# A change to a kernel

A Trainium2 kernel in Tile. Each change is traced through the code before it is run; then its result is given, and at the end why.

## The inputs

The reference program's inputs, by name, type and shape:

~~~text
x: float32 [4, 56, 56, 96]
L0_conv_norm_w: float32 [96]
L0_conv_norm_b: float32 [96]
L0_conv_in_w: float32 [384, 96]
L0_conv_out_w: float32 [96, 192]
L0_conv_ssm_dtw: float32 [4, 192, 12]
L0_conv_ssm_dtb: float32 [4, 192]
L0_conv_ssm_xw: float32 [4, 44, 192]
L0_conv_ssm_Alog: float32 [4, 192, 16]
L0_conv_ssm_D: float32 [4, 192]
L0_conv_dir_w: float32 [4]
L0_conv_norm2_w: float32 [96]
L0_conv_norm2_b: float32 [96]
L0_conv_ffn_w1: float32 [384, 96]
L0_conv_ffn_b1: float32 [384]
L0_conv_ffn_w2: float32 [96, 384]
L0_conv_ffn_b2: float32 [96]
L1_conv_dw_w: float32 [96, 1, 3, 3]
L1_conv_dw_b: float32 [96]
L1_conv_bn1_g: float32 [96]
L1_conv_bn1_b: float32 [96]
L1_conv_bn1_m: float32 [96]
L1_conv_bn1_v: float32 [96]
L1_conv_pw_w: float32 [96, 96]
L1_conv_pw_b: float32 [96]
L1_conv_bn2_g: float32 [96]
L1_conv_bn2_b: float32 [96]
L1_conv_bn2_m: float32 [96]
L1_conv_bn2_v: float32 [96]
L1_conv_ln_g: float32 [96]
L1_conv_ln_b: float32 [96]
L1_conv_in_proj_w: float32 [384, 96]
L1_conv_conv_w: float32 [192, 1, 3, 3]
L1_conv_conv_b: float32 [192]
L1_conv_x_proj_w: float32 [4, 38, 192]
L1_conv_dt_w: float32 [4, 192, 6]
L1_conv_dt_b: float32 [4, 192]
L1_conv_A_logs: float32 [768, 16]
L1_conv_Ds: float32 [768]
L1_conv_out_norm_g: float32 [192]
L1_conv_out_norm_b: float32 [192]
L1_conv_out_proj_w: float32 [96, 192]
L1_conv_fus_w: float32 [96, 192]
L1_conv_fus_b: float32 [96]
L1_conv_fus_ln_g: float32 [96]
L1_conv_fus_ln_b: float32 [96]
L2_attn_Wqkv: float32 [96, 288]
L2_attn_bqkv: float32 [288]
L2_attn_Wff: float32 [96, 96]
L2_attn_bff: float32 [96]
L2_ffn_W1: float32 [384, 96]
L2_ffn_b1: float32 [384]
L2_ffn_W2: float32 [96, 384]
L2_ffn_b2: float32 [96]
L3_attn_Wqkv: float32 [96, 288]
L3_attn_bqkv: float32 [288]
L3_attn_Wff: float32 [96, 96]
L3_attn_bff: float32 [96]
L3_ffn_W1: float32 [384, 96]
L3_ffn_b1: float32 [384]
L3_ffn_W2: float32 [96, 384]
L3_ffn_b2: float32 [96]
~~~

## The kernel

This version passes the check below. Parts that the changes do not touch are left out, as marked.

~~~python
from contextlib import ExitStack
from itertools import chain, cycle
import numpy as np
import concourse.bass as bass
import concourse.tile as tile
from concourse import mybir
from concourse._compat import with_exitstack
from concourse.masks import make_identity
F32 = mybir.dt.float32
F16 = mybir.dt.float16
BF16 = mybir.dt.bfloat16
F8 = mybir.dt.float8e5
AF = mybir.ActivationFunctionType
ALU = mybir.AluOpType
AX = mybir.AxisListType
NB = 4
HS = 56
L = HS * HS
C = 96
DI = 192
NS = 16
NE = 2
NG = 3
NQ = 4
NT = 112
CW = 448
CR = CW // HS
NCW = L // CW
CS = 448
TOKENS = slice(1, CS + 1)
NCS = L // CS
RANK = (12, 6)
NW, LATE_NW = 13, 20
NWIN = 3
OWN = (3, 4)
OWN_TAIL = (3,)
SPARE = (1.2, 3.0)
ACT_LIMIT, PE_LIMIT = 4.3, 6.0
SOFTPLUS = 2
BANKS, LATE_BANKS = 2, 4
DEPTH, LATE_DEPTH = 3, 6
ORDER = (((0, 0), (0, 1), (1, 0), (1, 1)), ((0, 1), (1, 0), (1, 1), (0, 0)))
WD = NE * 128 + NE * C + NE + NE * NQ * NG
class Cols:
    def __init__(self, rows):
        self.rows, self.parts, self.at, self.n = rows, [], {}, 0
    def add(self, name, a):
        a = np.asarray(a)
        a = a.reshape(a.shape[0], -1)
        if a.shape[0] < self.rows:
            a = np.concatenate([a, np.zeros((self.rows - a.shape[0], a.shape[1]), a.dtype)], 0)
        self.at[name] = (self.n, a.shape[1])
        self.parts.append(a)
        self.n += a.shape[1]
    def array(self):
        return np.ascontiguousarray(np.concatenate(self.parts, 1))
def _in_blocks(w):
    u, z = w[..., :DI], w[..., DI:]
    return np.concatenate([u[..., :128], z[..., :128], u[..., 128:], z[..., 128:]], -1)
def lay_out(i):
    i = {k: np.asarray(v) for k, v in i.items()}
    c96, c128, w96, w128, q96, q128 = Cols(C), Cols(128), Cols(C), Cols(128), Cols(C), Cols(128)
    p0, p1 = "L0_conv_", "L1_conv_"
    for n in ("norm_w", "norm_b", "norm2_w", "norm2_b", "ffn_b2"):
        c96.add("0" + n, i[p0 + n][:, None])
    for n in (
        "dw_b bn1_g bn1_b bn1_m bn1_v pw_b bn2_g bn2_b bn2_m bn2_v ln_g ln_b fus_b fus_ln_g fus_ln_b"
    ).split():
        c96.add("1" + n, i[p1 + n][:, None])
    c96.add("1dw_w", i[p1 + "dw_w"].reshape(C, 9))
    for l in "23":
        c96.add(l + "bq", i[f"L{l}_attn_bqkv"][:C, None])
# ... lines 73 to 75 left out
    scan = (
        (i[p0 + "ssm_xw"], i[p0 + "ssm_dtw"], i[p0 + "ssm_dtb"], i[p0 + "ssm_Alog"], i[p0 + "ssm_D"]),
        (
            i[p1 + "x_proj_w"],
            i[p1 + "dt_w"],
            i[p1 + "dt_b"],
            i[p1 + "A_logs"].reshape(4, DI, NS),
            i[p1 + "Ds"].reshape(4, DI),
        ),
    )
    wd = np.zeros((2, 4, 128, WD), np.float32)
    for l, (xw, dw, db, al, dd) in enumerate(scan):
        r = RANK[l]
        for k in range(4):
# ... lines 90 to 95 left out
            wt[32 : 32 + r] = dw[k].T
            bias = np.zeros((128, NE), np.float32)
            bias[:C] = db[k].reshape(NE, C).T
            a = al[k].reshape(NE, NG, 32, 4, NQ).transpose(3, 2, 0, 4, 1).reshape(128, -1)
            wd[l, k] = np.concatenate([m.reshape(128, -1), wt, bias, a], 1)
        c128.add(f"{l}D", dd.T.reshape(NE, C, 4).swapaxes(0, 1))
    c128.add("0dir", np.broadcast_to(i[p0 + "dir_w"], (128, 4)))
    c128.add("0b1", i[p0 + "ffn_b1"].reshape(3, 128).T)
    for n, v in (
        ("1conv_b", i[p1 + "conv_b"][:, None]),
        ("1conv_w", i[p1 + "conv_w"].reshape(DI, 9)),
        ("1g", i[p1 + "out_norm_g"][:, None]),
        ("1b", i[p1 + "out_norm_b"][:, None]),
    ):
        c128.add(n + "a", v[:128])
        c128.add(n + "b", v[128:])
    w96.add("0in", _in_blocks(i[p0 + "in_w"].T))
    w96.add("1in", _in_blocks(i[p1 + "in_proj_w"].T))
    w96.add("0w1", i[p0 + "ffn_w1"].T)
    w96.add("1pw", i[p1 + "pw_w"])
    f = i[p1 + "fus_w"].T
    w96.add("1fa", f[:C])
    w96.add("1fb", f[C:])
    w96.add("1out", i[p1 + "out_proj_w"])
    w = i[p0 + "out_w"].T
    w128.add("0outa", w[:128])
# ... lines 122 to 131 left out
    arrays.update({k: v.array() for k, v in cols.items()})
    return arrays, {k: v.at for k, v in cols.items()}
class Net:
    def __init__(self, ctx, tc, aps, at, out):
        self.tc, self.nc, self.aps, self.at, self.out = tc, tc.nc, aps, at, out
        pool = lambda name, **kw: ctx.enter_context(tc.tile_pool(name=name, **kw))
        self.const = pool("const", bufs=1)
        self.big = pool("big", bufs=1)
        self.psum = pool("psum", bufs=1, space=bass.MemoryType.PSUM)
        self.dram = pool("dram", bufs=1, space=bass.MemoryType.DRAM)
        self.nw, self.depth, self.banks, self.ring = NW, DEPTH, BANKS, None
# ... lines 143 to 146 left out
        self.held, self.lend, self.live, self.g = 0, 0, [], {}
        self.backlog, self.limit, self.paced = [0.0, 0.0], ACT_LIMIT, False
        self.U = [self.big.tile([C, L], F32, name=f"U{e}") for e in range(NE)]
        self.Y = [self.big.tile([C, L], F32, name=f"Y{e}") for e in range(NE)]
        self.wp = pool("work", bufs=2)
        self.scan_pool = ExitStack()
        self.sp = self.scan_pool.enter_context(tc.tile_pool(name="scan", bufs=2))
        self.pool = pool
        d = lambda name, *shape: [self.dram.tile(list(shape), F32, name=f"{name}{i}") for i in range(NB)]
        self.xd, self.xrd = d("x", C, L), d("xr", C, L)
        self.ud, self.zd, self.yd, self.md = d("u", DI, L), d("z", DI, L), d("y", DI, L), d("m", DI, L)
    def late(self):
        self.scan_pool.close()
        self.wp = self.pool("late", bufs=2)
        self.nw, self.depth, self.banks = LATE_NW, LATE_DEPTH, LATE_BANKS
        tags = (("ps", BANKS), ("da0", 1), ("da1", 1), ("da2", 1), ("pp", 1), ("b", 1), ("y", 1))
        self.ring = cycle([t for t in tags for _ in range(t[1])])
    def ps(self):
        tag, bufs = next(self.ring) if self.ring else ("ps", BANKS)
        return self.psum.tile([128, 512], F32, tag=tag, name=tag, bufs=bufs)
    def w(self, rows=128):
        return self.wp.tile([128, CW], F32, tag="w", name="w", bufs=self.nw)[:rows]
    def par(self, group, name):
        a, n = self.at[group][name]
        return self.tiles[group][:, a : a + n]
    def fold(self, name, w, g=None):
        nc = self.nc
        n = w.shape[1]
        o = self.const.tile([C, n], F32, name=name)
        if g is not None:
            nc.vector.tensor_scalar_mul(o, w, g)
            w = o
        ps = self.ps()
        nc.tensor.matmul(ps[:C, :n], self.avg96, w, start=True, stop=True)
        nc.vector.tensor_tensor(o, w, ps[:C, :n], ALU.subtract)
        return o
    def fold_bias(self, name, w, b, extra=None):
        nc = self.nc
        o = self.const.tile([128, 3], F32, name=name)
        ps = self.ps()
        for m in range(3):
            nc.tensor.matmul(ps[:, m : m + 1], w[:, 128 * m : 128 * m + 128], b, start=True, stop=True)
        if extra is None:
            nc.vector.tensor_copy(o, ps[:, :3])
        else:
            nc.vector.tensor_tensor(o, ps[:, :3], extra, ALU.add)
        return o
    def small(self, name, rows, cols, *terms):
        nc = self.nc
        o = self.const.tile([rows, cols], F32, name=name)
        ps = self.ps()
        for i, (a, b) in enumerate(terms):
            nc.tensor.matmul(ps[:rows, :cols], a, b, start=i == 0, stop=i == len(terms) - 1)
        nc.vector.tensor_copy(o, ps[:rows, :cols])
        return o
    def setup(self):
        nc, tc, const = self.nc, self.tc, self.const
        par = self.par
        self.tiles = {}
        for g in ("c96", "c128", "w128"):
            t = const.tile(list(self.aps[g].shape), F32, name=g)
            nc.scalar.dma_start(t, self.aps[g])
            self.tiles[g] = t
        self.qkv = const.tile([C + 1, 2, 3 * C], F32, name="qkv")
        for n in range(2):
            nc.scalar.dma_start(self.qkv[C : C + 1, n, :], self.aps["bqkv"][n : n + 1, :])
        self.ident = const.tile([128, 128], F32, name="ident")
        make_identity(nc, self.ident)
        self.four = const.tile([128, 32], F32, name="four")
        nc.vector.tensor_reduce(self.four, self.ident.rearrange("p (s d) -> p d s", s=4), AX.X, ALU.add)
        self.avg96 = const.tile([C, C], F32, name="avg96")
        nc.vector.memset(self.avg96, 1.0 / C)
        self.cen96 = const.tile([C, C], F32, name="cen96")
        nc.vector.tensor_tensor(self.cen96, self.ident[:C, :C], self.avg96, ALU.subtract)
        self.avg192 = const.tile([128, 1], F32, name="avg192")
        nc.vector.memset(self.avg192, 1.0 / DI)
        self.neg192 = const.tile([128, 128], F32, name="neg192")
        nc.vector.memset(self.neg192, -1.0 / DI)
        self.cen192 = const.tile([128, 128], F32, name="cen192")
        nc.vector.tensor_tensor(self.cen192, self.ident, self.neg192, ALU.add)
        self.power = const.tile([128, 4], F32, name="power")
        nc.vector.memset(self.power, -0.5)
        self.eps = {}
        for e in (1e-5, 1e-6):
            self.eps[e] = const.tile([128, 1], F32, name=f"eps{int(1e6 * e + 0.5)}")
            nc.vector.memset(self.eps[e], e)
        self.mask = const.tile([C, 6, 16], F32, name="mask")
# ... lines 234 to 242 left out
        w = const.tile([128, 4], F32, name="wts")
        m = const.tile([128, 1], F32, name="wmax")
# ... lines 245 to 251 left out
        self.cscale = const.tile([128, 4], F32, name="cscale")
# ... lines 253 to 255 left out
        for l in range(2):
            dv = par("c128", f"{l}D")[:C].rearrange("p (e k) -> p e k", e=NE)
            s = const.tile([C, NE], F32, name=f"dsum{l}")
            if l == 0:
                dw = const.tile([C, NE, 4], F32, name="dw")
# ... lines 261 to 263 left out
            g = const.tile([C, NE, C], F32, name=f"skip{l}")
# ... lines 265 to 268 left out
        for n, bias in (("bn1", "1dw_b"), ("bn2", "1pw_b")):
            s = const.tile([C, 1], F32, name=n + "s")
            t = const.tile([C, 1], F32, name=n + "t")
# ... lines 272 to 279 left out
        self.w1q = const.tile([C, 2, 3, 128], F8, name="w1q")
        self.w2q = const.tile([128, 2, 3, C], F8, name="w2q")
        self.b1q = const.tile([128, 2, 3], F32, name="b1q")
        self.b2q = const.tile([C, 2], F32, name="b2q")
        with tc.tile_pool(name="stage", bufs=1) as st:
            self.sel = const.tile([128, NQ, 128], BF16, name="sel")
            parts = st.tile([128, 128], F32, name="parts")
# ... lines 287 to 293 left out
            t = st.tile([C, 2, 3, 128], F32, name="q96")
            nc.scalar.dma_start(t.rearrange("p l m f -> p (l m f)"), self.aps["q96"])
            nc.vector.tensor_copy(self.w1q, t, saturate=False)
            t = st.tile([128, 2, 3, C], F32, name="q128")
            nc.scalar.dma_start(t.rearrange("p l m f -> p (l m f)"), self.aps["q128"])
            nc.vector.tensor_copy(self.w2q, t, saturate=False)
            for n, l in enumerate("23"):
                t = st.tile([128, 3], F8, name="b1s")
                nc.vector.tensor_copy(t, par("c128", l + "b1"), saturate=False)
                nc.vector.tensor_copy(self.b1q[:, n, :], t)
                t = st.tile([C, 1], F8, name="b2s")
                nc.vector.tensor_copy(t, par("c96", l + "b2"), saturate=False)
                nc.vector.tensor_copy(self.b2q[:, n : n + 1], t)
            t = st.tile(list(self.aps["w96"].shape), F32, name="w96")
# ... lines 308 to 320 left out
            self.wff = const.tile([C, 2, C], F32, name="wff")
            self.wqt = const.tile([C, 2, C], F32, name="wqt")
            for n, l in enumerate("23"):
                f = st.tile([C, 3 * C], F32, name="qkvf")
# ... lines 325 to 333 left out
            t = st.tile([C, C], F32, name="pws")
# ... lines 335 to 340 left out
            for n, s in (("a", slice(0, 128)), ("b", slice(128, DI))):
                rows = s.stop - s.start
                y = self.small("wy" + n, rows, C, (out[:, s], par("w96", "1fb")))
                for l, p in ((self.wyg, "1g"), (self.wyb, "1b")):
                    t = const.tile([rows, C], F32, name="w" + p + n)
                    nc.vector.tensor_scalar_mul(t, y, par("c128", p + n)[:rows])
                    l.append(t)
    def in_order(self, a, orient, lo, n):
        a = a.rearrange("p (h w) -> p w h" if orient else "p (h w) -> p h w", w=HS)
        return a[:, lo // HS : (lo + n) // HS, :]
    def pp(self):
        return self.psum.tile([128, 512], F32, tag="pp", name="pp", bufs=1)[:, :CS]
    def project_step(self, ch, e):
        if e == 0:
            ch.ps = self.pp()
        self.nc.tensor.matmul(
            ch.ps.rearrange("p (a b) -> p a b", b=HS), ch.par.wx[:, e],
            self.in_order(self.U[e], ch.orient, ch.c * CS, CS), start=e == 0, stop=e == NE - 1,
        )
    def parameters(self, ch):
        nc, sp = self.nc, self.sp
        if ch.step == 0:
            self.p = p = Step()
            wd = sp.tile([128, WD], F32, name="wd")
# ... lines 365 to 371 left out
            p.na = sp.tile([128, NE, NQ, NG], F32, name="na")
            p.carry = sp.tile([128, NE, NQ, NG], F32, name="carry")
        ch.par = self.p
    def inputs(self, ch):
        if ch.first:
            assert (ch.l, ch.i) in self.ready
            for n in range(NCS)[:: -1 if ch.rev else 1]:
                a = slice(n * CS, (n + 1) * CS)
                for e in range(NE):
                    self.nc.sync.dma_start(self.U[e][:, a], self.ud[ch.i][C * e : C * e + C, a])
    def rows(self, ch):
        nc, sp, p = self.nc, self.sp, ch.par
        if ch.step == 0:
            na = p.na.rearrange("p e q g -> p (e q g)")
            nc.scalar.activation(na, p.alog, AF.Exp)
            nc.scalar.mul(na, na, -1.0)
        ch.cf = sp.tile([128, CS], F32, name="cf")
        if ch.l == 0:
            nc.scalar.activation(ch.cf, ch.ps, AF.Copy, scale=self.cscale[:, ch.k : ch.k + 1])
        else:
            nc.scalar.copy(ch.cf, ch.ps)
    def step_sizes(self, ch):
        nc = self.nc
        ch.cd = self.dram.tile([2 * NS, CS], F32, tag="cd", name="cd", bufs=3)
        nc.sync.dma_start(ch.cd, ch.cf[: 2 * NS])
        ch.pd = [self.step_size(ch, 0, self.pp())]
    def step_size(self, ch, e, ps):
        rows = slice(32, 32 + RANK[ch.l])
        self.nc.tensor.matmul(ps[:C], ch.par.wt[rows, C * e : C * e + C], ch.cf[rows], start=True, stop=True)
        return ps[:C]
    def step_size_ahead(self, ch):
        if self.held < BANKS:
            ch.pd.append(self.step_size(ch, 1, self.ps()[:, :CS]))
    def softplus(self, ch):
        for e in range(NE):
            if e == len(ch.pd):
                ch.pd.append(self.step_size(ch, e, self.pp()))
            dt = self.sp.tile([C, CS], F32, name="dtc")
            self.nc.scalar.activation(dt, ch.pd[e], AF.Softplus, bias=ch.par.dtb[:, e : e + 1])
            ch.dtc.append(dt)
    def times_u(self, ch, e):
        du = self.sp.tile([C, CS], F32, name="duc")
        self.nc.gpsimd.tensor_tensor(
            du.rearrange("p (a b) -> p a b", b=HS),
            ch.dtc[e].rearrange("p (a b) -> p a b", b=HS),
            self.in_order(self.U[e], ch.orient, ch.c * CS, CS),
            ALU.mult,
        )
        ch.duc.append(du)
    def park(self, l, t):
        d = self.dram.tile([C, CS], F32, tag="dd", name="dd", bufs=8)
        self.nc.sync.dma_start(d, t)
        l.append(d)
    def spread(self, l, d, name):
        t = self.sp.tile([128, NG, CS], F32, name=name)
        for s in range(4):
            self.nc.sync.dma_start(t[32 * s : 32 * s + 32], d.rearrange("(g d) t -> d g t", d=32))
        l.append(t)
    def fetch(self, ch, q):
        t = self.sp.tile([128, 2, CS], F32, name="cb", bufs=6)
        rows = ch.cd.rearrange("(k n) t -> n k t", k=2)
        for s in range(4):
            self.nc.sync.dma_start(t[32 * s : 32 * s + 32], rows[q + 4 * s].partition_broadcast(32))
        ch.cb.append(t)
    def prepare(self, ch, follow, r):
        if r == 0:
            self.spread(ch.du, ch.dud[1], "du")
            self.spread(ch.dt, ch.dtd[1], "dt")
            self.fetch(ch, 3)
        if follow is None:
            return
        if r == 0:
            self.rows(follow)
        elif r == 1:
            self.step_sizes(follow)
            self.split(follow, 0)
        elif r == 2:
            self.softplus(follow)
            self.split(follow, 1)
        elif r == 3:
            self.times_u(follow, 0)
            for e in range(NE):
                self.park(follow.dtd, follow.dtc[e])
        elif r == 4:
            self.times_u(follow, 1)
            self.park(follow.dud, follow.duc[0])
            self.spread(follow.dt, follow.dtd[0], "dt")
        elif r == 5:
            self.park(follow.dud, follow.duc[1])
            self.spread(follow.du, follow.dud[0], "du")
        if r > 4:
            self.fetch(follow, r - 5)
    def prepare_ahead(self, far, r):
        if far is not None:
            if r == 2:
                self.parameters(far)
            elif r == 5:
                self.inputs(far)
            elif r > 5:
                self.project_step(far, r - 6)
    def spread_b(self, ch, q):
        ps = self.psum.tile([128, 512], F32, tag="b", name="b", bufs=1)[:, :CS]
        self.nc.tensor.matmul(ps, self.sel[:, q], self.upper(ch.cf), start=True, stop=True)
        return ps
    def upper(self, x):
        return x.bitcast(BF16).rearrange("p (t h) -> p t h", h=2)[:, :, 1]
    def split(self, ch, n):
        x = ch.cf[64 + 32 * n :]
        self.nc.gpsimd.tensor_tensor(x, x, self.upper(x), ALU.subtract)
    def scans(self):
        nc, sp = self.nc, self.sp
        chunks = []
        for l in range(2):
            for i in range(NB):
                for n, (orient, rev) in enumerate(ORDER[l]):
                    for step in range(NCS):
                        ch = Step()
                        ch.l, ch.i, ch.orient, ch.rev, ch.step = l, i, orient, rev, step
                        ch.k = 2 * orient + rev if l == 0 else orient + 2 * rev
                        ch.c = NCS - 1 - step if rev else step
                        ch.n, ch.first = n, n == 0 and step == 0
                        ch.skip = n == 0
                        ch.last = n == 3 and step == NCS - 1
                        for n_ in ("dt", "du", "cb", "dtc", "duc", "dtd", "dud"):
                            setattr(ch, n_, [])
                        chunks.append(ch)
        first, second = chunks[:2]
        self.held = 0
        self.parameters(first)
        self.inputs(first)
        self.project_step(first, 0)
        self.project_step(first, 1)
        for r in range(8):
            self.prepare(Step(), first, r) if r else self.rows(first)
        self.parameters(second)
        self.project_step(second, 0)
        self.project_step(second, 1)
        rounds = [(ch, e, q) for ch in chunks for e in range(NE) for q in range(NQ)]
        nexts = dict(zip(chunks, chunks[1:]))
        afters = dict(zip(chunks, chunks[2:]))
        da = [self.psum.tile([128, 512], F32, name=f"da{g}")[:, : CS + 2] for g in range(NG)]
        for t in da:
            nc.vector.memset(t, 0.0)
        def decay(n, g):
            ch, e, q = rounds[n]
            nc.scalar.activation(da[g][:, TOKENS], ch.dt[e][:, g], AF.Exp, scale=ch.par.na[:, e, q, g : g + 1])
        def begin(n):
            ch, e, q = rounds[n]
            b = self.spread_b(ch, q)
            v = sp.tile([128, NG, CS + 2], F32, name="v", bufs=3)
            ahead = NQ * e + q not in (OWN_TAIL if ch.l and ch.i else OWN)
            if ahead:
                nc.gpsimd.tensor_tensor(v[:, 2, TOKENS], ch.du[e][:, 2], ch.cb[q][:, 1], ALU.mult)
            if ch.step:
                at = CS + 1 if ch.rev else 0
                nc.scalar.copy(v[:, :, at : at + 1], ch.par.carry[:, e, q].unsqueeze(2))
            return b, v, ahead
        nxt = begin(0)
        for g in range(NG):
            decay(0, g)
        late = []
        for n, (ch, e, q) in enumerate(rounds):
            r = NQ * e + q
            c = 1 if ch.step else 0
            way = slice(CS + c, 0, -1) if ch.rev else slice(1 - c, CS + 1)
            end = 1 if ch.rev else CS
            b, v, ahead = nxt
            for g in range(2 if ahead else 3):
                nc.vector.tensor_tensor(v[:, g, TOKENS], ch.du[e][:, g], b, ALU.mult)
            more = n + 1 < len(rounds)
            if more:
                nxt = begin(n + 1)
            ended = None
            if len(late) == 2:
                ended = late.pop(0)
                self.add_up(*ended)
            self.prepare(ch, nexts.get(ch), r)
            self.half_round()
            self.spend((0.6, 0, 3.8, 0, 0, 0, 0, 0)[r], (0, 1.3, 0, 0, 0, 0, 1.3, 1.3)[r] + 1.3 * (r % NQ == 2))
            self.limit = ACT_LIMIT if r >= SOFTPLUS else 0.5 + 0.95 * 2 * (SOFTPLUS - r)
            yield "C", n, r
            self.prepare_ahead(afters.get(ch), r)
            for g in range(NG):
                if g == 2:
                    self.half_round()
                    if ended and ended[2] == NQ - 1:
                        self.spend(0.6, 0)
                        self.keep_sums(*ended[:3])
                    if r < SOFTPLUS:
                        self.limit -= 0.95
                    yield "F", n, r
                    if r == 1 and ch in nexts:
                        self.step_size_ahead(nexts[ch])
                nc.vector.tensor_tensor_scan(
                    v[:, g, way], da[g][:, way], v[:, g, way], 0.0, ALU.mult, ALU.add
                )
                if g == 2 and ch.step < NCS - 1:
                    nc.scalar.copy(ch.par.carry[:, e, q].unsqueeze(2), v[:, :, end : end + 1])
                if more:
                    decay(n + 1, g)
            hc = sp.tile([128, NG, CS], F32, name="hc")
            nc.gpsimd.tensor_tensor(hc, v[:, :, TOKENS], ch.cb[q][:, 0].unsqueeze(1).to_broadcast([128, NG, CS]), ALU.mult)
            late.append((ch, e, q, hc))
        for ended in late:
            self.add_up(*ended)
        self.keep_sums(ch, e, q)
        yield "C", len(rounds), 0
    def add_up(self, ch, e, q, hc):
        nc = self.nc
        if q == 0:
            self.y = self.psum.tile([128, 512], F32, tag="y", name="y", bufs=1)[:, :CS]
            o = self.y[:C].rearrange("p (a b) -> p a b", b=HS)
            a, w = (self.U[e], self.skip[ch.l][:, e]) if ch.skip else (self.Y[e], self.ident[:C, :C])
            nc.tensor.matmul(o, w, self.in_order(a, ch.orient, ch.c * CS, CS), start=True, stop=False)
        for n, g in enumerate((0, 1, 2, 2)):
            nc.tensor.matmul(
                self.y[32 * n : 32 * n + 32], self.four, hc[:, g], start=n == 3, stop=n == 3 or q == NQ - 1,
            )
    def keep_sums(self, ch, e, q):
        y = self.in_order(self.Y[e], ch.orient, ch.c * CS, CS)
        self.nc.scalar.copy(y, self.y[:C].rearrange("p (a b) -> p a b", b=HS))
        if ch.n < 3:
            return
        s = slice(ch.c * CS, (ch.c + 1) * CS) if ch.orient == 0 else slice(0, L)
        if ch.orient == 0 or ch.last:
            self.nc.sync.dma_start(self.yd[ch.i][C * e : C * e + C, s], self.Y[e][:, s])
        if e == NE - 1:
            self.kept = (ch.l, ch.i, ch.step + 1)
    def factor(self, *x):
        xc = self.ps()[:C, :CW]
        for n, t in enumerate(x):
            self.nc.tensor.matmul(xc, self.cen96, t, start=n == 0, stop=n == len(x) - 1)
        return xc
    def squares(self, xc):
        sq = self.w(xc.shape[0])
        self.nc.scalar.activation(sq, xc, AF.Square)
        return sq
    def spread_factor(self, eps, *terms):
        nc = self.nc
        ps = self.ps()
        blocks = [slice(q * NT, (q + 1) * NT) for q in range(4)]
        for q, b in enumerate(blocks):
            for n, (sq, avg) in enumerate(terms):
                nc.tensor.matmul(ps[:NT, q : q + 1], sq[:, b], avg, start=n == 0, stop=n == len(terms) - 1)
        yield "F0 a.3"
        rs = self.wp.tile([NT, 4], F32, name="rs", bufs=6)
        nc.scalar.activation(rs, ps[:NT, :4], AF.Identity, bias=self.eps[eps][:NT])
        nc.gpsimd.tensor_tensor(rs, rs, self.power[:NT], ALU.pow)
        yield "C1 p2.4"
        ps = self.ps()[:C, :CW]
        for q, b in enumerate(blocks):
            nc.tensor.matmul(
                ps[:, b], rs[:, q : q + 1].to_broadcast([NT, C]), self.ident[:NT, :NT], start=True, stop=True
            )
        return ps
    def normed(self, eps, x, held, out=None):
        xc = self.factor(x)
        yield "F0 a.5"
        sq = self.squares(xc)
        yield "C1 p1"
        f = yield from self.spread_factor(eps, (sq, self.avg96[:, :1]))
        yield f"C{held}"
        out = self.w(C) if out is None else out
        self.nc.vector.tensor_tensor(out, x, f, ALU.mult)
        return out
    def project(self, l, i, xr, s):
        nc = self.nc
        b = self.in_b[l]
        d = (self.ud, self.md)[l][i]
        yield "C2 p2.6"
        ps = []
        for m in (1, 2):
            ps.append(self.ps()[:, :CW])
            nc.tensor.matmul(ps[-1], self.in_w[l][:, 128 * m : 128 * m + 128], xr, start=True, stop=True)
        yield "C1 a3.8"
        t = [self.w(), self.w()]
        nc.scalar.activation(t[0], ps[0], AF.Silu, bias=b[:, 1:2])
        nc.scalar.activation(t[1][64:], ps[1][64:], AF.Silu, bias=b[64:, 2:3])
        yield "F1 a.6 p1.3"
        nc.scalar.activation(t[1][:64], ps[1][:64], AF.Identity, bias=b[:64, 2:3])
        p = self.ps()[:, :CW]
        nc.tensor.matmul(p, self.in_w[l][:, :128], xr, start=True, stop=True)
        yield "F0 a.6"
        nc.sync.dma_start(self.zd[i][:128, s], t[0])
        nc.sync.dma_start(self.zd[i][128:, s], t[1][64:])
        nc.sync.dma_start(d[128:, s], t[1][:64])
        t = self.w()
        nc.scalar.activation(t, p, AF.Identity, bias=b[:, 0:1])
        yield "C0"
        nc.sync.dma_start(d[:128, s], t)
    def get(self, d, rows, s):
        t = self.w(rows)
        self.nc.sync.dma_start(t, d[:, s])
        return t
    def diagonals(self, *weights):
        t = self.wp.tile([128, 9, 192], F32, name="dg", bufs=1)
        out, n = [], 0
        for w in weights:
            p = w.shape[0]
            d = t[:p, :, n : n + p]
            for tap in range(9):
                self.nc.gpsimd.tensor_scalar_mul(d[:, tap], self.ident[:p, :p], w[:, tap : tap + 1])
                yield "F0"
            out.append(d)
            n += p
        return out
    def conv(self, diag, win, lo, *parts):
        taps = [4, 0, 1, 2, 3, 5, 6, 7, 8]
        for n, tap in enumerate(taps):
            dy, dx = tap // 3 - 1, tap % 3 - 1
            x0, x1 = max(0, -dx), min(HS, HS - dx)
            for ps, r0, rows in parts:
# ... lines 684 to 688 left out
                )
            if n % 2 and n < 8:
                yield ("F1 p2.2", "C1 p2.2")[n // 2 % 2]
    def window(self, d, rows, c):
        lo, hi = max(0, CR * c - 1), min(HS, CR * c + CR + 1)
        t = self.wp.tile([128, CR + 2, HS], F32, name="win", bufs=NWIN)[:rows]
        self.nc.sync.dma_start(
            t[:, : hi - lo].rearrange("p a b -> p (a b)"), d[:, lo * HS : hi * HS]
        )
        return t, lo
    def overlap(self, part, n, depth=9, ready=lambda c: True):
        live, c = [], 0
        while live or c < n:
            if self.slot == "C" and c < n and len(self.live) < min(depth, self.depth) and ready(c):
                live.append([part(c), "C0", 0])
                self.live.append(live[-1])
                c += 1
            for g in list(live):
                place, *times = g[1].split()
                new = int(place[1:])
                times = {t[0]: float(t[1:]) for t in times}
                act, pe = times.get("a", 0.0), times.get("p", 0.0)
                fits = sum(h[2] for h in self.live) - g[2] + new <= self.banks - self.lend
                if place[0] == self.slot and fits and self.room(act, pe):
                    self.spend(act, pe)
                    g[1], g[2] = next(g[0], None), new
                    if g[1] is None:
                        live.remove(g)
                        self.live.remove(g)
            self.held = sum(h[2] for h in self.live)
            yield
    def spend(self, act, pe):
        self.backlog = [a + b for a, b in zip(self.backlog, (act, pe))]
    def half_round(self):
        self.backlog = [max(0.0, a - b) for a, b in zip(self.backlog, SPARE)]
    def room(self, act, pe):
        a, p = self.backlog
        return not self.paced or (act == 0 or a + act <= self.limit) and (pe == 0 or p + pe <= PE_LIMIT)
    def load(self, i):
        nc = self.nc
        def part(c):
# ... lines 730 to 735 left out
            for q in range(4):
                nc.tensor.transpose(ps[:, q * NT : (q + 1) * NT], t[:, q, :], self.ident[:NT, :NT])
            yield "F0 a.5"
            x = self.w(C)
            nc.scalar.copy(x, ps)
            yield "C1 p1.3"
            nc.sync.dma_start(self.xd[i][:, s], x)
            xr = yield from self.normed(1e-6, x, 0)
# ... lines 744 to 746 left out
    def middle(self, i):
# ... lines 748 to 750 left out
        def part(c):
            s = slice(c * CW, (c + 1) * CW)
            d, z = self.yd[i], self.zd[i]
            ya, yb, za, zb = self.get(d[:128], 128, s), self.get(d[128:], 64, s), self.get(z[:128], 128, s), self.get(z[128:], 64, s)
            x = self.get(self.xd[i], C, s)
            yield "C0"
            yield "C0"
# ... lines 758 to 760 left out
            ps = self.ps()[:C, :CW]
            nc.tensor.matmul(ps, par("w128", "0outa"), ya, start=True, stop=False)
            nc.tensor.matmul(ps, par("w128", "0outb")[:64], yb, start=False, stop=True)
            yield "C1 p1.3"
            nc.vector.tensor_tensor(x, x, ps, ALU.add)
            xr = yield from self.normed(1e-6, x, 1)
            g, ps = [], [self.ps()[:, :CW]]
            nc.tensor.matmul(ps[0], self.w1[:, :128], xr, start=True, stop=True)
            yield "C0 a3.2"
            g.append(self.w())
            nc.scalar.activation(g[0], ps[0], AF.Gelu, bias=self.b1[:, :1])
            yield "C2 p2.6"
            for m in (1, 2):
                ps.append(self.ps()[:, :CW])
                nc.tensor.matmul(ps[m], self.w1[:, m * 128 : (m + 1) * 128], xr, start=True, stop=True)
            yield "C0 a3.8"
            for m in (1, 2):
                g.append(self.w())
                nc.scalar.activation(g[m], ps[m], AF.Gelu, bias=self.b1[:, m : m + 1])
            yield "C1 p3.9"
            ps = self.ps()[:C, :CW]
            for m in range(3):
                nc.tensor.matmul(ps, w2[:, m, :], g[m], start=m == 0, stop=m == 2)
            yield "C1 p1.3"
            nc.vector.scalar_tensor_tensor(x, ps, par("c96", "0ffn_b2"), x, ALU.add, ALU.add)
            nc.sync.dma_start(self.xd[i][:, s], x)
# ... lines 787 to 792 left out
        def convolve(c):
# ... lines 794 to 799 left out
            yield from self.conv(dga, wa, lo, (ps, c * CR, CR))
            yield "C0 a3.2"
            t = self.w()
            nc.scalar.activation(t, ps, AF.Silu, bias=par("c128", "1conv_ba"))
            yield "C1 p2.2"
            ps = self.ps()
            o = [ps[64 * h : 64 * h + 64, : CW // 2] for h in range(2)]
            yield from self.conv(dgb, wb, lo, *[(o[h], c * CR + h * CR // 2, CR // 2) for h in range(2)])
            nc.sync.dma_start(self.ud[i][:128, s], t)
            yield "C0 a3.4"
            t = self.w(64)
            for h in range(2):
                nc.scalar.activation(
                    t[:, h * CW // 2 : (h + 1) * CW // 2], o[h], AF.Silu, bias=par("c128", "1conv_bb")[:64]
                )
            yield "C0"
# ... lines 816 to 818 left out
    def run(self, part):
        got = []
        def whole(_):
            yield "C1"
            got.append((yield from part))
        yield from self.overlap(whole, 1)
        return got[0]
    def fuse(self, i):
# ... lines 827 to 831 left out
        def part(c):
            s = slice(c * CW, (c + 1) * CW)
            d, z = self.yd[i], self.zd[i]
            za, zb = self.get(z[:128], 128, s), self.get(z[128:], 64, s)
            win, lo = self.window(self.xd[i], C, c)
            yield "C0"
            yield "C1 p2.2"
            ps = self.ps()[:C, :CW]
            yield from self.conv(dgx, win, lo, (ps, c * CR, CR))
            ya, yb = self.get(d[:128], 128, s), self.get(d[128:], 64, s)
            yield "F0 a.7"
            fo = self.w(C)
            nc.scalar.activation(fo, ps, AF.Relu, bias=self.bn1[1], scale=self.bn1[0])
            yield "C1 p3.9"
            ps = self.ps()[:C, :CW]
            nc.tensor.matmul(ps, self.wc, fo, start=True, stop=False)
            nc.tensor.matmul(ps, self.wyb[0], za, start=False, stop=False)
            nc.tensor.matmul(ps, self.wyb[1], zb, start=False, stop=True)
            yield "F0 a.6"
            nc.scalar.activation(fo, ps, AF.Identity, bias=self.bf)
            yield "C1 p2.6"
            pa = self.ps()[:, :CW]
            nc.tensor.matmul(pa, self.cen192, ya, start=True, stop=False)
            nc.tensor.matmul(pa, self.neg192[:64], yb, start=False, stop=True)
            yield "F1 a.5"
            sa = self.squares(pa)
            yield "C1 p2.6"
            nc.vector.tensor_tensor(za, za, pa, ALU.mult)
            pb = self.ps()[:64, :CW]
            nc.tensor.matmul(pb, self.neg192[:, :64], ya, start=True, stop=False)
            nc.tensor.matmul(pb, self.cen192[:64, :64], yb, start=False, stop=True)
            yield "F1 a.5"
            nc.scalar.activation(yb, pb, AF.Square)
            yield "C1 p1.5"
            nc.vector.tensor_tensor(zb, zb, pb, ALU.mult)
            f = yield from self.spread_factor(1e-5, (sa, self.avg192), (yb, self.avg192[:64]))
            yield "F0 a.5"
            rs = self.w(C)
            nc.scalar.copy(rs, f)
            yield "C1 p2.6"
            ps = self.ps()[:C, :CW]
            nc.tensor.matmul(ps, self.wyg[0], za, start=True, stop=False)
            nc.tensor.matmul(ps, self.wyg[1], zb, start=False, stop=True)
            yield "C1 p2.6"
            nc.vector.tensor_tensor(rs, rs, ps, ALU.mult)
            xc = self.factor(fo, rs)
            yield "F0 a1.1"
            sq = self.squares(xc)
            nc.scalar.activation(fo, xc, AF.Copy, scale=par("c96", "1fus_ln_g"))
            yield "C1 p1"
            f = yield from self.spread_factor(1e-5, (sq, self.avg96[:, :1]))
            yield "C1"
# ... lines 884 to 887 left out
            nc.gpsimd.tensor_tensor(x, fo, win[:, r : r + CR].rearrange("p a b -> p (a b)"), ALU.add)
            yield "F0 a.5"
            nc.scalar.activation(x, x, AF.Identity, bias=par("c96", "1fus_ln_b"))
            yield "C1 p1.3"
            nc.sync.dma_start(self.md[i][:C, s], x)
            yield from self.gram(0, i, c, x, s)
        yield from self.overlap(part, NCW, ready=lambda c: self.kept >= (1, i, c + 1))
    def attend(self, i):
        nc = self.nc
        par = self.par
        for n in range(2):
            wq, bq = yield from self.run(self.attention(n, self.g.pop(i)))
            def ffn(c):
                s = slice(c * CW, (c + 1) * CW)
                d = self.md[i][:C]
                x, xr = self.get(d, C, s), self.get(self.xrd[i], C, s)
                yield "C0"
                yield "C1 p1.3"
                ps = self.ps()[:C, :CW]
                nc.tensor.matmul(ps, wq, xr, start=True, stop=True)
                yield "C1 p1.3"
                nc.vector.scalar_tensor_tensor(x, ps, bq, x, ALU.add, ALU.add)
                xc = self.factor(x)
                yield "F0 a1.1"
                sq = self.squares(xc)
                xs = self.w(C)
                nc.scalar.copy(xs, xc)
                yield "C1 p1"
                f = yield from self.spread_factor(1e-5, (sq, self.avg96[:, :1]))
                yield "C1 p.6"
                xq = self.wp.tile([C, CW], F8, name="xq", bufs=self.depth)
                nc.vector.tensor_tensor(xq, xs, f, ALU.mult, saturate=False)
                h = self.wp.tile([128, 3, CW], F16, name="h", bufs=self.depth - 1)
                ps = self.ps()[:, :CW]
                nc.tensor.matmul(ps, self.w1q[:, n, 0, :], xq, start=True, stop=True)
                yield "F0 a1.1"
                nc.scalar.copy(h[:, 0], ps)
                nc.scalar.activation(h[:, 0], h[:, 0], AF.Relu, bias=self.b1q[:, n, :1])
                yield "C2 p1.2"
                ps = []
                for m in (1, 2):
                    ps.append(self.ps()[:, :CW])
                    nc.tensor.matmul(ps[-1], self.w1q[:, n, m, :], xq, start=True, stop=True)
                yield "F0 a2.2"
                for m in (1, 2):
                    nc.scalar.copy(h[:, m], ps[m - 1])
                    nc.scalar.activation(h[:, m], h[:, m], AF.Relu, bias=self.b1q[:, n, m : m + 1])
                yield "C1 p1.5"
                hq = self.wp.tile([128, 3, CW], F8, name="hq", bufs=self.depth - 1)
                nc.vector.tensor_copy(hq, h, saturate=False)
                ps = self.ps()[:C, :CW]
                for m in range(3):
                    nc.tensor.matmul(ps, self.w2q[:, n, m, :], hq[:, m], start=m == 0, stop=m == 2)
                yield "F0 a1.1"
                y = self.wp.tile([C, CW], F16, name="yq", bufs=self.depth - 1)
                nc.scalar.copy(y, ps)
                nc.scalar.activation(y, y, AF.Identity, bias=self.b2q[:, n : n + 1])
                yield "C0"
                nc.gpsimd.tensor_tensor(x, x, y, ALU.add)
                yield "C1 p1.3"
                if n == 0:
                    nc.sync.dma_start(d[:, s], x)
                    yield from self.gram(1, i, c, x, s)
                    return
                ps = self.ps()
                for q in range(4):
                    nc.tensor.transpose(ps[:NT, q * C : (q + 1) * C], x[:, q * NT : (q + 1) * NT], self.ident[:C, :C])
                yield "F0 a.5"
                o = self.w()
                nc.scalar.copy(o[:NT, : 4 * C], ps[:NT, : 4 * C])
                yield "C0"
                nc.sync.dma_start(
# ... lines 960 to 963 left out
    def gram(self, n, i, c, x, s):
        nc = self.nc
        xr = self.wp.tile([C + 1, CW], F32, name="xra", bufs=self.depth)
# ... lines 967 to 970 left out
        ps = self.ps()
        for q in range(4):
            nc.tensor.transpose(ps[:NT, q * m : (q + 1) * m], xr[:, q * NT : (q + 1) * NT], self.ident[:m, :m])
        yield "F0 a.5"
        t = self.w()
        nc.scalar.copy(t[:NT, : 4 * m], ps[:NT, : 4 * m])
        yield "C1 p2.4"
        ps = self.ps()[:m, :m]
# ... lines 979 to 982 left out
        if c == 0:
            self.g[i] = self.wp.tile([m, m], F32, name="gram", bufs=3)
            nc.vector.tensor_copy(self.g[i], ps)
        else:
            nc.vector.tensor_tensor(self.g[i], self.g[i], ps, ALU.add)
    def attention(self, n, g):
        nc = self.nc
        m = C + 1
        def step(rows, *terms):
            ps = self.ps()[:rows, :C]
            nc.tensor.matmul(ps, *terms, start=True, stop=True)
            o = self.wp.tile([m, C], F32, tag="at", name="at", bufs=2)[:rows]
            return ps, o
        ps, gv = step(m, g, self.qkv[:, n, 2 * C :])
        yield "C1"
        nc.vector.tensor_copy(gv, ps)
        ps, kv = step(C, gv, self.qkv[:, n, C : 2 * C])
        yield "C1"
        nc.vector.tensor_tensor(kv, ps, self.mask.rearrange("p a b -> p (a b)"), ALU.mult)
        ps, p = step(C, kv, self.wff[:, n])
# ... lines 1003 to 1005 left out
        ps = self.ps()[:C, :1]
        nc.tensor.matmul(ps, p, self.par("c96", l + "bq"), start=True, stop=True)
        yield "C1"
        bq = self.wp.tile([C, 1], F32, name="bq", bufs=2)
        nc.vector.tensor_tensor(bq, ps, self.par("c96", l + "bff"), ALU.add)
        ps, _ = step(C, self.wqt[:, n], p)
        yield "C0"
        wq = self.wp.tile([C, C], F32, name="wq", bufs=2)
# ... lines 1014 to 1018 left out
def tile_net(ctx: ExitStack, tc: tile.TileContext, aps, at, out):
    net = Net(ctx, tc, aps, at, out)
    def go_on(lanes):
        return [lane for lane in lanes if next(lane, lane) is not lane]
    def alone(lanes):
        net.slot, net.lend, net.paced = "C", 0, False
        while lanes:
            lanes = go_on(lanes)
            net.slot = "CF"[net.slot == "C"]
    alone([net.load(0)])
    beside = [
        [net.load(1), net.load(2), net.load(3)], [net.middle(0)], [net.middle(1)], [net.middle(2)], [net.middle(3)],
        [net.fuse(0), net.attend(0)], [net.fuse(1), net.attend(1)], [net.fuse(2), net.attend(2)],
    ]
    rounds = 4 * NCS * NE * NQ
    E = mybir.EngineType
    with tc.manual_schedule(engines={E.PE, E.Activation, E.DVE, E.Pool}):
        lanes = []
        for slot, n, r in net.scans():
            p, u = divmod(n, rounds)
            net.slot, net.lend, net.paced = slot, int(r == 1), True
            if slot == "C" and u == 2 and p < 8:
                assert p > 5 or not lanes
                lanes.append(chain(*beside[p]))
                if p == 7:
                    lanes.insert(0, chain(net.fuse(3), net.attend(3)))
            if n > 1 and p < 8:
                lanes = go_on(lanes)
    net.late()
    alone(lanes)
def kernel(**inputs):
    import concourse.bacc as _bacc
    from concourse.bass_utils import run_bass_kernel_spmd as _run
    shape, dtype = inputs["x"].shape, inputs["x"].dtype
    data, at = lay_out(inputs)
    nc = _bacc.Bacc("TRN2", target_bir_lowering=False, num_devices=1)
    arrays, aps = {}, {}
    for name, a in data.items():
        arrays[f"in_{name}_dram"] = a
        aps[name] = nc.dram_tensor(
            f"in_{name}_dram", a.shape, mybir.dt.from_np(a.dtype), kind="ExternalInput"
        ).ap()
    out = nc.dram_tensor("out_0_dram", (NB, L, C), mybir.dt.from_np(dtype), kind="ExternalOutput").ap()
    with tile.TileContext(nc) as tc:
        tile_net(tc, aps, at, out)
    r = _run(nc, [arrays], core_ids=[0])
    return r.results[0]["out_0_dram"].reshape(shape)
~~~

## The check

Each version is built for the chip and then run in the instruction-level simulator with its race detector on. The run must end, and the outputs must be finite and agree with the reference within bounds. A version can fail by a data race, a semaphore race, a deadlock, NaN or inf, wrong values, a read of memory that it has not written, or a refusal by the build. The simulator fills memory that was never written with NaN and refuses most reads of bytes that still belong to an earlier tile. Tile gives a tile its slot at its first write; tiles of one tag take their slots in the order in which the code first writes them, while other ready work may be reordered; a deadlock over slots is found when the kernel is built.

## Change 1, to the kernel above

~~~diff
--- before.py
+++ after.py
@@ -32,8 +32,8 @@
 RANK = (12, 6)
 NW, LATE_NW = 13, 20
 NWIN = 3
-OWN = (3, 4)
-OWN_TAIL = (3,)
+OWN = (3, 4, 6)
+OWN_TAIL = (3, 4)
 SPARE = (1.2, 3.0)
 ACT_LIMIT, PE_LIMIT = 4.3, 6.0
 SOFTPLUS = 2
@@ -428,7 +428,7 @@
             self.nc.sync.dma_start(t[32 * s : 32 * s + 32], d.rearrange("(g d) t -> d g t", d=32))
         l.append(t)
     def fetch(self, ch, q):
-        t = self.sp.tile([128, 2, CS], F32, name="cb", bufs=6)
+        t = self.sp.tile([128, 2, CS], F32, name="cb", bufs=5)
         rows = ch.cd.rearrange("(k n) t -> n k t", k=2)
         for s in range(4):
             self.nc.sync.dma_start(t[32 * s : 32 * s + 32], rows[q + 4 * s].partition_broadcast(32))
@@ -522,10 +522,12 @@
             ahead = NQ * e + q not in (OWN_TAIL if ch.l and ch.i else OWN)
             if ahead:
                 nc.gpsimd.tensor_tensor(v[:, 2, TOKENS], ch.du[e][:, 2], ch.cb[q][:, 1], ALU.mult)
+            return b, v, ahead
+        def carried(n, v):
+            ch, e, q = rounds[n]
+            at = CS + 1 if ch.rev else 0
             if ch.step:
-                at = CS + 1 if ch.rev else 0
                 nc.scalar.copy(v[:, :, at : at + 1], ch.par.carry[:, e, q].unsqueeze(2))
-            return b, v, ahead
         nxt = begin(0)
         for g in range(NG):
             decay(0, g)
@@ -538,6 +540,11 @@
             b, v, ahead = nxt
             for g in range(2 if ahead else 3):
                 nc.vector.tensor_tensor(v[:, g, TOKENS], ch.du[e][:, g], b, ALU.mult)
+            self.prepare(ch, nexts.get(ch), r)
+            self.half_round()
+            self.spend((0.6, 0, 3.8, 0, 0, 0, 0, 0)[r], (0, 1.3, 0, 0, 0, 0, 1.3, 1.3)[r] + 1.3 * (r % NQ == 2))
+            self.limit = ACT_LIMIT if r >= SOFTPLUS else 0.5 + 0.95 * 2 * (SOFTPLUS - r)
+            yield "C", n, r
             more = n + 1 < len(rounds)
             if more:
                 nxt = begin(n + 1)
@@ -545,11 +552,6 @@
             if len(late) == 2:
                 ended = late.pop(0)
                 self.add_up(*ended)
-            self.prepare(ch, nexts.get(ch), r)
-            self.half_round()
-            self.spend((0.6, 0, 3.8, 0, 0, 0, 0, 0)[r], (0, 1.3, 0, 0, 0, 0, 1.3, 1.3)[r] + 1.3 * (r % NQ == 2))
-            self.limit = ACT_LIMIT if r >= SOFTPLUS else 0.5 + 0.95 * 2 * (SOFTPLUS - r)
-            yield "C", n, r
             self.prepare_ahead(afters.get(ch), r)
             for g in range(NG):
                 if g == 2:
@@ -569,7 +571,9 @@
                     nc.scalar.copy(ch.par.carry[:, e, q].unsqueeze(2), v[:, :, end : end + 1])
                 if more:
                     decay(n + 1, g)
-            hc = sp.tile([128, NG, CS], F32, name="hc")
+                    if g == 0:
+                        carried(n + 1, nxt[1])
+            hc = sp.tile([128, NG, CS], F32, name="hc", bufs=3)
             nc.gpsimd.tensor_tensor(hc, v[:, :, TOKENS], ch.cb[q][:, 0].unsqueeze(1).to_broadcast([128, NG, CS]), ALU.mult)
             late.append((ch, e, q, hc))
         for ended in late:
@@ -647,8 +651,9 @@
         t = [self.w(), self.w()]
         nc.scalar.activation(t[0], ps[0], AF.Silu, bias=b[:, 1:2])
         nc.scalar.activation(t[1][64:], ps[1][64:], AF.Silu, bias=b[64:, 2:3])
-        yield "F1 a.6 p1.3"
+        yield "F0 a.6"
         nc.scalar.activation(t[1][:64], ps[1][:64], AF.Identity, bias=b[:64, 2:3])
+        yield "C1 p1.3"
         p = self.ps()[:, :CW]
         nc.tensor.matmul(p, self.in_w[l][:, :128], xr, start=True, stop=True)
         yield "F0 a.6"
@@ -708,7 +713,8 @@
                 new = int(place[1:])
                 times = {t[0]: float(t[1:]) for t in times}
                 act, pe = times.get("a", 0.0), times.get("p", 0.0)
-                fits = sum(h[2] for h in self.live) - g[2] + new <= self.banks - self.lend
+                held = sum(h[2] for h in self.live) - g[2] + new
+                fits = held <= self.banks - self.lend or new <= g[2] and held <= self.banks
                 if place[0] == self.slot and fits and self.room(act, pe):
                     self.spend(act, pe)
                     g[1], g[2] = next(g[0], None), new
@@ -917,24 +923,25 @@
                 yield "C1 p.6"
                 xq = self.wp.tile([C, CW], F8, name="xq", bufs=self.depth)
                 nc.vector.tensor_tensor(xq, xs, f, ALU.mult, saturate=False)
-                h = self.wp.tile([128, 3, CW], F16, name="h", bufs=self.depth - 1)
+                hq = self.wp.tile([128, 3, CW], F8, name="hq", bufs=self.depth)
+                def relu(m, ps):
+                    h = self.wp.tile([128, CW], F16, name="h", bufs=2)
+                    nc.scalar.copy(h, ps)
+                    nc.scalar.activation(h, h, AF.Relu, bias=self.b1q[:, n, m : m + 1])
+                    nc.scalar.activation(hq[:, m], h, AF.Copy, saturate=False)
                 ps = self.ps()[:, :CW]
                 nc.tensor.matmul(ps, self.w1q[:, n, 0, :], xq, start=True, stop=True)
-                yield "F0 a1.1"
-                nc.scalar.copy(h[:, 0], ps)
-                nc.scalar.activation(h[:, 0], h[:, 0], AF.Relu, bias=self.b1q[:, n, :1])
+                yield "F0 a1.7"
+                relu(0, ps)
                 yield "C2 p1.2"
                 ps = []
                 for m in (1, 2):
                     ps.append(self.ps()[:, :CW])
                     nc.tensor.matmul(ps[-1], self.w1q[:, n, m, :], xq, start=True, stop=True)
-                yield "F0 a2.2"
+                yield "F0 a3.3"
                 for m in (1, 2):
-                    nc.scalar.copy(h[:, m], ps[m - 1])
-                    nc.scalar.activation(h[:, m], h[:, m], AF.Relu, bias=self.b1q[:, n, m : m + 1])
+                    relu(m, ps[m - 1])
                 yield "C1 p1.5"
-                hq = self.wp.tile([128, 3, CW], F8, name="hq", bufs=self.depth - 1)
-                nc.vector.tensor_copy(hq, h, saturate=False)
                 ps = self.ps()[:C, :CW]
                 for m in range(3):
                     nc.tensor.matmul(ps, self.w2q[:, n, m, :], hq[:, m], start=m == 0, stop=m == 2)
@@ -1036,7 +1043,7 @@
         lanes = []
         for slot, n, r in net.scans():
             p, u = divmod(n, rounds)
-            net.slot, net.lend, net.paced = slot, int(r == 1), True
+            net.slot, net.lend, net.paced = slot, int(r < 2), True
             if slot == "C" and u == 2 and p < 8:
                 assert p > 5 or not lanes
                 lanes.append(chain(*beside[p]))
~~~

### Trace

1. The hunks, in order.
- `OWN`, `OWN_TAIL`: more rounds in which VectorE, not GpSimd, forms `v[:, 2]`.
- `cb`: 6 slots become 5.
- `begin`: the carry copy becomes `carried`.
- `prepare`, pacing and `yield "C"` move ahead of `begin(n + 1)`.
- `carried(n + 1, nxt[1])` follows `decay(n + 1, 0)`; `hc` goes from 2 to 3 slots.
- `project`: the third matmul moves from an F segment to a C segment.
- `overlap`: `fits` gains a second clause.
- `attend`: `h` becomes `[128, CW]`, 2 slots; `hq` gets `depth` slots and is written by ScalarE.
- `lend` becomes `int(r < 2)`.

2. `OWN`: can a round lack its third product? `begin` returns `ahead`, and the round runs `for g in range(2 if ahead else 3)`. At r = 6 with `ahead` false, VectorE writes g = 0, 1, 2 from `ch.du[e]` and PSUM `b`. Each such instruction has one PSUM input and one SBUF input, legal for VectorE. The values come from the same `b` as g = 0 and 1. Every column of TOKENS gets written.

3. `cb`, run by hand. A chunk's c0, c1, c2 are fetched at r = 5, 6, 7 of the previous chunk and c3 at its own r = 0. The last read of c_q is the `hc` product at r = 4 + q.
- The follower's f0, at r = 5, takes the fifth slot.
- f1, at r = 6, needs c0, last read at the end of r = 4.
- f2, at r = 7, needs c1, last read at the end of r = 5.
- f3, at the next r = 0, needs c2, last read at r = 6.
- The f0 after that, at the next r = 5, needs c3, last read at r = 7.

Every release precedes its claim in code order. For the first chunk, fetches 0 to 2 occur in the initial loop and 3 at r = 0. Five slots suffice.

4. `prepare` before `begin`: does any claim now precede a last read of the old tile?
- `cf` has 2 slots. `rows(follow)` at r = 0 replaces the previous chunk's `cf`, whose last `spread_b` was emitted at that chunk's r = 6. The current `cf` sits in the other slot.
- `du`: `spread(ch.du, ch.dud[1])` at r = 0 replaces the previous chunk's du[1], last read by the multiplications of its r = 7. At r = 5 the follower's du[0] replaces du[0], last read at r = 3.
- `dt`: the follower's dt[0] at r = 4 replaces dt[0], last read by the r = 3 decay emitted in round 2. The r = 0 spread replaces a dt[1] last read in round 6.
- `b` has one bank. `begin(n + 1)` still follows the multiplications that read the old `b`.

At r = 7 `begin` needs the follower's du[0], cb[0] and split `cf`, written at r = 5, 5 and 1 to 2. At r = 4 it needs du[1], spread at r = 0. These hold.

5. `carried`: who writes the carry column before the scan? For n + 1 with `step` > 0, the copy reads `carry[:, e, q]`, written eight rounds earlier after that pair's g = 2 scan. It writes column 0, or 449 when reversed, inside round n; the scan runs in round n + 1. With `step` 0, `way` leaves the column out (c = 0). Round 0 has step 0, so it needs no call. `v` has 3 slots: when v(n + 1) is first written, v(n − 2) was last read by `hc` of round n − 2. In a non-ahead round the first write is this copy or the later VectorE product, still in tag order.

6. `hc` and `add_up`: at most two are in `late` when the third is written, after one has been popped, so 2 would do and 3 is looser. `y` (one bank) is claimed at q = 0; the earlier `keep_sums` at q = 3 sits in the preceding ended round. That order is kept.

7. Does manual order create a cycle on an engine? PE, ScalarE, VectorE and Pool follow code order. In steps 3 to 6 each data writer and each slot release comes earlier in code than its waiter, so code order itself is a valid order.

8. `project`: banks go 2, then 1 after the Silu calls, 0 after the Identity call, then 1 for `p`. Before, the second matmul ran beside the release in one F segment. Half-round count: old C1→F1→F0→C0 takes 1 + 2 + 1; new C1→F0→C1→F0→C0 takes 1 + 1 + 1 + 1. The lane does not lengthen by its slots. `t[0]` and `t[1]` stay live as before, and the last `t` is claimed after `xr` is last read.

9. `fits`: can the two `ps` banks be overfilled? The new clause needs `held <= self.banks`, so the total stays at 2. `step_size_ahead` claims one only if `self.held < BANKS`; that is after the F yield at r = 1. Softplus at r = 2 reads it inside `prepare`, which precedes the C yield of r = 2, so no lane claims a bank between. If 2 are held, softplus uses `pp` after the e = 0 reader. This closes.

10. `lend` at r = 0 holds back new claims only; could `assert p > 5 or not lanes` or the `ready` assertion trip? Step 8 shows no added slots and the new clause lets holders move on. The starts of load and middle are left out, so the full count cannot be formed; nothing printed shows a miss. The same holds for the 13 `w` slots, whose demand follows pacing.

11. `attend`: `h` is claimed, read twice and dropped inside `relu`, with no yield. `hq` is claimed at `relu(0)` and read by the `w2q` matmuls; at most `self.depth` parts are live, so `depth` slots serve. All of m = 0, 1, 2 are written before those matmuls. `yq` has `depth - 1`: its writers each hold a bank, so at most 2 early or 4 late. ScalarE takes a Copy with an fp16 SBUF input and an fp8 SBUF output; the Trainium skill's ScalarE page says computation is fp32 inside, so the rounding to fp8 is from the same fp16 value. `saturate=False` on `activation` is a new keyword for that builder; its acceptance is not printed, and it is printed for `tensor_copy` and `tensor_tensor`. The closure's `n` is read within the same outer pass, since each overlap finishes first.

12. Space per partition. Scan: hc +5376, cb −3584, so +1792. Work: h 5376 to 1792, hq 2688 to 4032, so −2240. The net is −448 bytes. Late shrinks too.

13. Forecast: no fault was found. The riskiest new access is the later carry copy into `v`, closed by `carried(n + 1, nxt[1])` standing before the scan of round n + 1. What remains open is the pacing-dependent assertions and slots, and the `saturate` keyword on ScalarE. A pass is the likely result.

Verdict before the run: it passes the check (chance of passing: 77 in 100).

### Result

The version passed the check. It also gave the right result on a Trainium2 chip.

## Why change 1 passed

A near version deadlocked:

~~~text
DeadlockException: Deadlock detected!
Tile ps_42653 (needed by I-42654, InstMatmult from kernel.py::938) is waiting for a slot of tag 'ps' (without tag= or offset=, a tile's tag is its name) of pool 'psum' (bufs=2); all of that tag's slots are held by ps_42617, ps_42651.
Tile h_42616 (needed by I-42634, InstTensorCopy from kernel.py::931) is waiting for a slot of tag 'h' (without tag= or offset=, a tile's tag is its name) of pool 'work' (bufs=2); all of that tag's slots are held by h_42427, h_42466.
[cut]
~~~

From that version to this one:

~~~diff
--- before.py
+++ after.py
@@ -429,5 +429,5 @@
         l.append(t)
     def fetch(self, ch, q):
-        t = self.sp.tile([128, 2, CS], F32, name="cb", bufs=6)
+        t = self.sp.tile([128, 2, CS], F32, name="cb", bufs=5)
         rows = ch.cd.rearrange("(k n) t -> n k t", k=2)
         for s in range(4):
@@ -574,5 +574,5 @@
                     if g == 0:
                         carried(n + 1, nxt[1])
-            hc = sp.tile([128, NG, CS], F32, name="hc")
+            hc = sp.tile([128, NG, CS], F32, name="hc", bufs=3)
             nc.gpsimd.tensor_tensor(hc, v[:, :, TOKENS], ch.cb[q][:, 0].unsqueeze(1).to_broadcast([128, NG, CS]), ALU.mult)
             late.append((ch, e, q, hc))
@@ -924,12 +924,14 @@
                 xq = self.wp.tile([C, CW], F8, name="xq", bufs=self.depth)
                 nc.vector.tensor_tensor(xq, xs, f, ALU.mult, saturate=False)
-                h = self.wp.tile([128, 3, CW], F16, name="h", bufs=self.depth - 1)
+                hq = self.wp.tile([128, 3, CW], F8, name="hq", bufs=self.depth)
+                def relu(m, ps):
+                    h = self.wp.tile([128, CW], F16, name="h", bufs=2)
+                    nc.scalar.copy(h, ps)
+                    nc.scalar.activation(h, h, AF.Relu, bias=self.b1q[:, n, m : m + 1])
+                    nc.scalar.activation(hq[:, m], h, AF.Copy, saturate=False)
                 ps = self.ps()[:, :CW]
                 nc.tensor.matmul(ps, self.w1q[:, n, 0, :], xq, start=True, stop=True)
-                hq = self.wp.tile([128, 3, CW], F8, name="hq", bufs=self.depth - 1)
                 yield "F0 a1.7"
-                nc.scalar.copy(h[:, 0], ps)
-                nc.scalar.activation(h[:, 0], h[:, 0], AF.Relu, bias=self.b1q[:, n, :1])
-                nc.scalar.activation(hq[:, 0], h[:, 0], AF.Copy, saturate=False)
+                relu(0, ps)
                 yield "C2 p1.2"
                 ps = []
@@ -939,7 +941,5 @@
                 yield "F0 a3.3"
                 for m in (1, 2):
-                    nc.scalar.copy(h[:, m], ps[m - 1])
-                    nc.scalar.activation(h[:, m], h[:, m], AF.Relu, bias=self.b1q[:, n, m : m + 1])
-                    nc.scalar.activation(hq[:, m], h[:, m], AF.Copy, saturate=False)
+                    relu(m, ps[m - 1])
                 yield "C1 p1.5"
                 ps = self.ps()[:C, :CW]
~~~

The easiest break was `attend`: a ScalarE copy out of a `ps` bank needs an `h` slot. In the near version one `[128, 3, CW]` `h` per part stayed live from the m = 0 copy until m = 2, across `yield "C2 p1.2"` and `yield "F0 a3.3"`, with `self.depth - 1` = 2 slots for up to 3 live parts.

The message fits that. `h_42616` waits on `h_42427` and `h_42466`, while `ps_42653` waits on `ps_42617` and `ps_42651`. Likely `ps_42617` is the bank I-42634 must empty, and I-42654 is an m = 1 or 2 matmul of a part holding `h`: bank waits for `h`, `h` for bank. `fits` counts banks and never slots of `h`.

Here `relu` claims `h`, reads it twice and ends with no yield, so its release needs no further bank. What crosses the yields is `hq`, with `bufs=self.depth`; `len(self.live) < min(depth, self.depth)` bounds its holders. The deciding rule comes from code and message: a slot held across a bank claim needs as many slots as live holders when one part can wait for the slot while the holders wait for its bank or, under a manual schedule, stand behind its claim in an engine's written order.

The starting kernel also had `h` at `self.depth - 1`; likely its pacing kept three parts out of that window (not run in isolation). Tile refused the near version, so it never reached a chip.

The trace in hindsight. Step 11 decided it: "no yield" inside `relu`, and `depth` slots for `hq`. It did not name the bank-and-`h` cycle that these lines remove; step 7 leaves `attend` out.

Step 6, "at most two are in `late` when the third is written, after one has been popped", is loose: one is left, and two only after the append. Its conclusion that two slots would do still holds.

Step 8, "the second matmul ran beside the release", is false: it is the third, the one over `[:, :128]`.

Step 10 rested on left-out lines. The pass settles its assertions and slot doubt for this build, and that ScalarE `activation` takes `saturate=False`.

To carry over. When a tile with fewer slots than live parts is written from a PSUM bank and held while its part claims more banks, check whether one part can wait for the slot while the holders wait for its bank or, under a manual schedule, stand behind its claim in an engine's written order; shortening the tile's life to one segment, or giving a slot per live part, removes that wait.
